# A change to a kernel

A Trainium2 kernel in Tile for eight cores. Each change is traced through the code before it is run; then its result is given, and at the end why.

## The inputs

From the reference program:

~~~python
kernel_name = 'mk_seq_postln_d1_jaxref_r8_5776bb'
~~~

The reference program's inputs, by name, type and shape, before any split over the cores:

~~~text
L0_attn_x: bfloat16 [8, 1024, 128]
L0_attn_wq: bfloat16 [128, 128]
L0_attn_wk: bfloat16 [128, 128]
L0_attn_wv: bfloat16 [128, 256]
L0_attn_wg: bfloat16 [128, 256]
L0_attn_wo: bfloat16 [256, 128]
L0_ffn_router_weight: bfloat16 [8, 128]
L0_ffn_gate_up_proj: bfloat16 [8, 256, 128]
L0_ffn_down_proj: bfloat16 [8, 128, 128]
~~~

## The kernel

This version passes the check below.

~~~python
from collections import defaultdict
import ml_dtypes
import numpy as np
from concourse import bass, mybir
A = mybir.AluOpType
F = mybir.ActivationFunctionType
AX = mybir.AxisListType
bf = mybir.dt.bfloat16
f32 = mybir.dt.float32
i32 = mybir.dt.int32
u32 = mybir.dt.uint32
S, D, NH, KD, HD = 1024, 128, 8, 16, 32
NC_, G, GT = 8, 4, 256
EPS = 1e-5
def input_shard_spec():
    return {"L0_attn_x": (("core_a", "core_b", "hbm"), None, None)}
def _tables():
    lin = np.linspace(0.0, 1.0, KD // 2, dtype=np.float32)
    ang = np.repeat((1.0 / np.float32(10000.0) ** lin).astype(np.float32), 2).astype(np.float64)
    pos = np.arange(S, dtype=np.float64)
    ld = np.log1p(-(2.0 ** (-5.0 - np.arange(NH, dtype=np.float64))))
    cos, sin = np.cos(pos[:, None] * ang), np.sin(pos[:, None] * ang)
    sgn = np.where(np.arange(KD) % 2 == 0, -1.0, 1.0)
    norm = np.cumsum(np.exp(pos[:, None] * ld[None, :]), axis=0)
    qs = np.exp((pos[:, None] - S / 2) * ld) / np.sqrt(norm)
    ks = np.exp(-(pos[:, None] - S / 2) * ld) * KD**-0.5
    q = np.stack([cos[:, None, :] * qs[:, :, None], (sin * sgn)[:, None, :] * qs[:, :, None]], axis=2)
    q = q.reshape(S, 2, 128).transpose(2, 1, 0)
    k = np.stack([cos[:, None, :] * ks[:, :, None], (sin * sgn)[:, None, :] * ks[:, :, None]], axis=1)
    k = k.reshape(NC_, 128, 256).transpose(1, 0, 2)
    b = ml_dtypes.bfloat16
    return np.ascontiguousarray(q).astype(b), np.ascontiguousarray(k).astype(b)
def _consts():
    b = ml_dtypes.bfloat16
    eye = np.eye(128)
    tri = (np.arange(128)[:, None] <= np.arange(128)[None, :]).astype(np.float64)
    cen = eye - 1.0 / 128
    blk = (np.arange(128)[:, None] // 32 == np.arange(4)[None, :]).astype(np.float64)
    ones = np.ones((128, 1))
    return np.concatenate([eye, tri, cen, blk, blk / 32, ones], axis=1).astype(b)
def _sel():
    s = np.zeros((8, 2, 128))
    for h in range(8):
        s[h, h // 4, (h % 4) * 32 : (h % 4) * 32 + 32] = 1
    return s.astype(ml_dtypes.bfloat16)
BA = [[24000.0, 18000.0, 12000.0, 6000.0] for _ in range(3)]
BM = [24000.0, 18000.0, 12000.0, 6000.0]
WINDOW = 60.0
PREP, PREP2, PREP3 = 24000.0, 18000.0, 12000.0
ENG = {}
TICK, COLS, PHASE = 3413.0, 3060, 1813.0
DVE_MASK = [(0, 1), (0, 1), (0,), (0,)]
POOL_W = [(0,), (0,), (0,), ()]
class Plan:
    CROSS = {"PE": 197, "V": 160, "A": 185, "P": 260, "D": 0}
    def __init__(self, banks):
        self.ops, self.banks = [], banks
    def op(self, eng, dur, reads, writes, fn, prio=0.0, cold=1.9, share=1.0):
        self.ops.append(dict(i=len(self.ops), e=eng, d=dur, r=list(reads), w=list(writes), fn=fn, p=prio, c=cold, s=share, deps=set(), succ=set()))
    def solve(self):
        window = WINDOW
        ops = self.ops
        writers, readers = defaultdict(list), defaultdict(list)
        users = defaultdict(set)
        for o in ops:
            for b in o["r"]:
                o["deps"].update(writers[b])
                readers[b].append(o["i"])
            for b in o["w"]:
                o["deps"].update(readers[b])
                o["deps"].update(writers[b])
                if readers[b]:
                    writers[b], readers[b] = [], []
                writers[b].append(o["i"])
            for b in o["r"] + o["w"]:
                if b[0] == "#":
                    users[b].add(o["i"])
            o["deps"].discard(o["i"])
        for o in ops:
            for j in o["deps"]:
                ops[j]["succ"].add(o["i"])
        rank = [0.0] * len(ops)
        for o in reversed(ops):
            t = 0.0
            for j in o["succ"]:
                t = max(t, rank[j] + self.lat(o, ops[j]))
            rank[o["i"]] = t + o["d"]
        fin, free = {}, defaultdict(float)
        left = {b: set(u) for b, u in users.items()}
        held, slots = {}, [0.0] * self.banks
        ndeps = [len(o["deps"]) for o in ops]
        ready = {o["i"]: 0.0 for o in ops if not o["deps"]}
        order, ticks = [], defaultdict(float)
        while ready:
            best = {}
            for i, t in ready.items():
                o = ops[i]
                need = [b for b in o["w"] if b[0] == "#" and b not in held]
                if need:
                    if len(slots) < len(need):
                        continue
                    t = max(t, sorted(slots)[len(need) - 1])
                t = max(t, free[o["e"]])
                best.setdefault(o["e"], []).append((t, i))
            assert best, "no bank free"
            pick = None
            for e, c in best.items():
                t0 = min(c)[0]
                t, i = min(((t, i) for t, i in c if t <= t0 + window), key=lambda a: (-(rank[a[1]] + ops[a[1]]["p"]), a[1]))
                if pick is None or t < pick[0]:
                    pick = (t, i)
            t, i = pick
            o = ops[i]
            del ready[i]
            for b in o["w"]:
                if b[0] == "#" and b not in held:
                    held[b] = True
                    slots.remove(min(slots))
            d = o["d"]
            o["fill"] = 0
            if o["e"] == "PE":
                gap = t - free["PE"] - 60
                while free["PE"] > 0 and gap > 0:
                    tick = int((t - gap + PHASE) // TICK)
                    n = 107 if ticks[tick - 1] >= COLS else 214
                    if gap < n:
                        break
                    ticks[tick] += 256
                    gap -= n
                    o["fill"] += 1
                tick = int((t + PHASE) // TICK)
                if ticks[tick - 1] < COLS:
                    d *= o["c"]
                ticks[tick] += o["s"] * o["d"] / 0.44
            f = t + d
            fin[i] = f
            o["f"] = d
            free[o["e"]] = f
            order.append((t, i))
            for b in set(o["r"] + o["w"]):
                if b in left:
                    left[b].discard(i)
                    if not left[b]:
                        slots.append(max(fin[u] + self.CROSS.get(ops[u]["e"], 0) for u in users[b]))
            for j in o["succ"]:
                ndeps[j] -= 1
                if ndeps[j] == 0:
                    ready[j] = max(fin[k] + self.lat(ops[k], ops[j]) for k in ops[j]["deps"])
        assert len(order) == len(ops)
        self.end = max(fin.values())
        self.busy = {e: sum(o["d"] for o in ops if o["e"] == e) for e in free}
        order.sort(key=lambda a: a[0])
        self.trace = [(t, ops[i]) for t, i in order]
        return [ops[i] for _, i in order]
    def lat(self, a, b):
        if a["e"] == b["e"]:
            return {"PE": 0.0, "V": 127.0, "A": 130.0, "P": 60.0}.get(a["e"], 0.0)
        return self.CROSS.get(a["e"], 0)
def ps(n):
    return 1.042 * n + 68
def fast(n):
    return 0.52 * n + 68
def act(n):
    return 0.833 * n + 52
def pool(n):
    return 2.02 * n + 106
def mm(*n):
    return sum(max(0.44 * k, 28.0) for k in n)
def kernel(tc, ins, outs):
    nc = tc.nc
    V, SC, P, T = nc.vector, nc.scalar, nc.gpsimd, nc.tensor
    x, out = ins["L0_attn_x"], outs[0]
    qnp, knp = _tables()
    qtab_d = nc.inline_tensor(qnp, name="qtab_c")
    ktab_d = nc.inline_tensor(knp, name="ktab_c")
    const_d = nc.inline_tensor(_consts(), name="misc_c")
    sel_d = nc.inline_tensor(_sel(), name="sel_c")
    iota_d = nc.inline_tensor(np.tile(np.arange(8, dtype=np.float32), (128, 1)), name="iota_c")
    with (
        tc.sbuf_pool(name="one", bufs=1) as one,
        tc.tile_pool(name="dr", bufs=1, space=bass.MemoryType.DRAM) as dr,
        tc.psum_pool(name="pst", bufs=1) as pst,
        tc.psum_pool(name="ps", bufs=6) as ps_pool,
    ):
        xs = one.tile([128, NC_, 128], bf, name="xs")
        cst = one.tile([128, 393], bf, name="cst")
        sel = one.tile([8, 2, 128], bf, name="sel")
        W = one.tile([128, 512], bf, name="W")
        wg = one.tile([128, 2, 128], bf, name="wg")
        wq = one.tile([128, 128], bf, name="wq")
        qtab = one.tile([128, 2, S], bf, name="qtab")
        ktab = one.tile([128, NC_, 256], bf, name="ktab")
        gu = one.tile([128, 16, 128], bf, name="gu")
        dn = one.tile([128, 8, 128], bf, name="dn")
        wo = one.tile([128, 2, 128], bf, name="wo")
        rw = one.tile([8, 128], bf, name="rw")
        iota = one.tile([128, 8], f32, name="iota")
        xv = x[0].rearrange("(c p) d -> p c d", p=128)
        nc.sync.dma_start(out=xs[:, 0:4], in_=xv[:, 0:4])
        nc.scalar.dma_start(out=cst[:], in_=const_d[:])
        nc.scalar.dma_start(out=W[:, 0:128], in_=ins["L0_attn_wk"][:])
        nc.sync.dma_start(out=W[:, 256:512], in_=ins["L0_attn_wv"][:])
        nc.scalar.dma_start(out=wq[:], in_=ins["L0_attn_wq"][:])
        nc.sync.dma_start(out=ktab[:, 0:4], in_=ktab_d[:, 0:4])
        nc.sync.dma_start(out=qtab[:, :, 0:512], in_=qtab_d[:, :, 0:512])
        nc.sync.dma_start(out=wg[:].rearrange("p k d -> p (k d)"), in_=ins["L0_attn_wg"][:])
        nc.sync.dma_start(out=xs[:, 4:8], in_=xv[:, 4:8])
        nc.sync.dma_start(out=ktab[:, 4:8], in_=ktab_d[:, 4:8])
        nc.sync.dma_start(out=qtab[:, :, 512:1024], in_=qtab_d[:, :, 512:1024])
        nc.sync.dma_start(out=wo[:], in_=ins["L0_attn_wo"].rearrange("(k p) d -> p k d", p=128))
        nc.sync.dma_start(out=rw[:], in_=ins["L0_ffn_router_weight"][:])
        nc.sync.dma_start(out=sel[:], in_=sel_d[:])
        nc.sync.dma_start(out=iota[:], in_=iota_d[:])
        nc.sync.dma_start(out=gu[:], in_=ins["L0_ffn_gate_up_proj"].rearrange("e (u f) h -> f (e u) h", u=2))
        nc.sync.dma_start(out=dn[:], in_=ins["L0_ffn_down_proj"].rearrange("e h f -> h e f"))
        ident, tri, cen = cst[:, 0:128], cst[:, 128:256], cst[:, 256:384]
        blk4, blkm, ones = cst[:, 384:388], cst[:, 388:392], cst[:, 392:393]
        zero = one.tile([128, 512], bf, name="zero")
        V.memset(zero[:], 0.0)
        v = one.tile([128, NC_, NH, 33], bf, name="v")
        V.memset(v[:, :, :, 32:33], 1.0)
        mhalf = one.tile([128, 2], f32, name="mhalf")
        V.memset(mhalf[:], -0.5)
        warm = one.tile([128, 1], f32, name="warm")
        SC.activation(warm[:], zero[:, 0:1], F.Silu)
        def sb(shape, dt, name):
            return one.tile(shape, dt, name=name)
        Wq2 = sb([128, 2, 4, 2, KD], bf, "Wq2")
        xT = sb([128, S], bf, "xT")
        wo_c = sb([128, 2, 136], bf, "wo_c")
        wr_lo = sb([128, 2, 8], bf, "wr_lo")
        cx = sb([128, 136], bf, "cx")
        rw_lo = sb([128, 8], bf, "rw_lo")
        rwT = sb([128, 8], bf, "rwT")
        woT = sb([128, 2, 128], bf, "woT")
        guT = sb([128, 16, 128], bf, "guT")
        dnTc = sb([128, 8, 128], bf, "dnTc")
        Q2 = sb([128, 2, S], bf, "Q2")
        K2 = sb([128, 2, S], bf, "K2")
        kr = sb([128, NC_, NH, 2, KD], bf, "kr")
        kprod = sb([128, NC_, 2, 128], bf, "kprod")
        sgT = sb([128, 2, S], bf, "sgT")
        sm = [[sb([128, 2, 2, 128], bf, f"sm{g}_{r}") for r in range(4)] for g in range(G)]
        stb = [sb([128, 2, 33], bf, f"stb{i}") for i in range(NC_)]
        kb = [sb([128, 2, 4], bf, f"kb{i}") for i in range(NC_)]
        hT = sb([128, S], bf, "hT")
        wdr = [dr.tile([8, GT], bf, name=f"wdr{g}") for g in range(G)]
        wbc = [sb([128, 8, GT], bf, f"wbc{g}") for g in range(G)]
        mine = [sb([128, 2, 128], bf, f"mine{g}") for g in range(G)]
        recv = [sb([128, 8, 256], bf, f"recv{g}") for g in range(G)]
        st = pst.tile([128, 2, 33], f32, name="st")
        plan = Plan(6)
        tiles = {}
        def bank(name, shape, dt):
            if name not in tiles:
                tiles[name] = ps_pool.tile(shape, dt, name="p_" + name[1:], tag="b")
            return tiles[name]
        def move(eng, n, dst, src):
            return (fast(n), lambda: V.tensor_copy(dst(), src())) if eng == "V" else (act(n), lambda: SC.copy(dst(), src()))
        def mop(key, n, reads, writes, dst, src, pr):
            eng = ENG.get(key, "V")
            d, fn = move(eng, n, dst, src)
            plan.op(eng, d, reads, writes, fn, pr)
        for name, t in (
            ("xs0", 2800), ("cst", 3080), ("wk", 3270), ("wv", 3470), ("ktab0", 4300), ("wq", 4450), ("qtab0", 5250), ("wg", 5400),
            ("xs1", 6150), ("ktab1", 6900), ("qtab1", 7700), ("wo", 8100), ("rw", 8100), ("sel", 8100), ("iota", 8200),
            ("gu", 11200), ("dn", 12600),
        ):
            plan.op("L" + name, t, [], [name], None, 0)
        op = plan.op
        wp = pst.tile([128, 256], f32, name="wp")
        def fill(n):
            for _ in range(n):
                T.matmul(wp[:], lhsT=zero[:, 0:128], rhs=zero[:, 0:256], start=True, stop=True)
        def warmup():
            fill(14)
        op("PE", 1400, [], ["warm"], warmup, 1e6)
        wk2 = W[:, 0:256].rearrange("p (s m two) -> p s m two", s=2, two=2)
        wqv = wq[:].rearrange("p (t h d) -> p t h d", t=2, h=4)
        wqs = wq[:].rearrange("p (t h m two) -> p t h m two", t=2, h=4, two=2)
        for i in range(2):
            op("P", 176, ["wk"], ["wk2"], lambda i=i: P.tensor_copy(wk2[:, 1, :, i], wk2[:, 0, :, 1 - i]), PREP)
        for t in range(2):
            w2v = Wq2[:, t, :, 1].rearrange("p h (m two) -> p h m two", two=2)
            op("P", 160, ["wq"], ["Wq2"], lambda t=t: P.tensor_copy(Wq2[:, t, :, 0], wqv[:, t]), PREP)
            for i in range(2):
                op("P", 160, ["wq"], ["Wq2"], lambda t=t, i=i, w2v=w2v: P.tensor_copy(w2v[:, :, :, i], wqs[:, t, :, :, 1 - i]), PREP)
        def make_xT(hf):
            def tr():
                p_ = bank(f"#xT{hf}", [128, 512], bf)
                for c in range(4):
                    T.transpose(p_[:, c * 128 : c * 128 + 128], xs[:, hf * 4 + c], ident)
            op("PE", mm(128, 128, 128, 128), [f"xs{hf}", "cst"], [f"#xT{hf}"], tr, (PREP, PREP2)[hf])
            op(
                "V", fast(512), [f"#xT{hf}"], [f"xT{hf}"],
                lambda: V.tensor_copy(xT[:, hf * 512 : hf * 512 + 512], bank(f"#xT{hf}", None, None)[:]), (PREP, PREP2)[hf])
        def prep_router():
            def a1():
                T.transpose(bank("#rw", [128, 8], bf)[:], rw[:], ident[0:8, 0:8])
            op("V", 105, ["cst"], ["cx0"], lambda: V.tensor_copy(cx[:, 0:128], cen), PREP2)
            op("PE", 28, ["rw", "cst"], ["#rw"], a1, PREP2)
            op("V", 75, ["#rw"], ["rwT"], lambda: V.tensor_copy(rwT[:], tiles["#rw"][:]), PREP2)
            op("PE", 28, ["rwT", "cst"], ["#rwc"], lambda: T.matmul(bank("#rwc", [128, 8], f32)[:], lhsT=cen, rhs=rwT[:], start=True, stop=True), PREP2)
            op("V", 77, ["#rwc"], ["cx1"], lambda: V.tensor_copy(cx[:, 128:136], tiles["#rwc"][:]), PREP2)
            op("V", 77, ["#rwc", "cx1"], ["rw_lo"], lambda: V.tensor_tensor(rw_lo[:], tiles["#rwc"][:], cx[:, 128:136], A.subtract), PREP2)
            def a2():
                for k in range(2):
                    T.transpose(bank("#woT", [128, 2, 128], bf)[:, k], wo[:, k], ident)
            op("PE", mm(128, 128), ["wo", "cst"], ["#woT"], a2, PREP2)
            op("V", fast(256), ["#woT"], ["woT"], lambda: V.tensor_copy(woT[:], tiles["#woT"][:]), PREP2)
            def a3():
                pr = bank("#wr", [128, 2, 136], f32)
                for k in range(2):
                    T.matmul(pr[:, k], lhsT=woT[:, k], rhs=cx[:], start=True, stop=False)
                    T.matmul(pr[:, k, 128:136], lhsT=woT[:, k], rhs=rw_lo[:], start=False, stop=True)
            op("PE", mm(136, 136, 8, 8), ["woT", "cx0", "cx1", "rw_lo"], ["#wr"], a3, PREP2)
            op("V", ps(272), ["#wr"], ["wo_c"], lambda: V.tensor_copy(wo_c[:], tiles["#wr"][:]), PREP2)
            op(
                "V", 85, ["#wr", "wo_c"], ["wr_lo"],
                lambda: V.tensor_tensor(wr_lo[:], tiles["#wr"][:, :, 128:136], wo_c[:, :, 128:136], A.subtract), PREP2)
        def prep_experts():
            for b in range(4):
                def tr(b=b):
                    p_ = bank(f"#ew{b}", [128, 4, 128], bf)
                    for i in range(4):
                        T.transpose(p_[:, i], gu[:, b * 4 + i], ident)
                op("PE", mm(128, 128, 128, 128), ["gu", "cst"], [f"#ew{b}"], tr, PREP3)
                mop(
                    f"guT{b}", 512, [f"#ew{b}"], [f"guT{b}"],
                    lambda b=b: guT[:, b * 4 : b * 4 + 4], lambda b=b: tiles[f"#ew{b}"][:], PREP3,
                )
            for b in range(2):
                def tr(b=b):
                    p_ = bank(f"#ed{b}", [128, 4, 128], f32)
                    for i in range(4):
                        T.matmul(p_[:, i], lhsT=dn[:, b * 4 + i], rhs=cen, start=True, stop=True)
                op("PE", mm(128, 128, 128, 128), ["dn", "cst"], [f"#ed{b}"], tr, PREP3)
                op("A", act(512), [f"#ed{b}"], [f"dnT{b}"], lambda b=b: SC.copy(dnTc[:, b * 4 : b * 4 + 4], tiles[f"#ed{b}"][:]), PREP3)
        def project(g, pr):
            gs = slice(g * GT, g * GT + GT)
            xt, half = f"xT{g // 2}", g // 2
            for cc in range(2):
                c = 2 * g + cc
                def kv(c=c):
                    p1 = bank(f"#kv{c}", [128, 512], f32)
                    T.matmul(p1[:], lhsT=xT[:, c * 128 : c * 128 + 128], rhs=W[:], start=True, stop=True)
                op("PE", mm(512), [xt, "wk", "wk2", "wv"], [f"#kv{c}"], kv, pr)
                op(
                    "V", ps(256), [f"#kv{c}", f"ktab{half}"], [f"kprod{c}"],
                    lambda c=c: V.tensor_tensor(
                        kprod[:, c].rearrange("p s d -> p (s d)"), tiles[f"#kv{c}"][:, 0:256], ktab[:, c], A.mult
                    ), pr,
                )
                op(
                    "A", act(256), [f"#kv{c}"], [f"v{c}"],
                    lambda c=c: SC.copy(v[:, c, :, 0:32], tiles[f"#kv{c}"][:, 256:512].rearrange("p (h d) -> p h d", h=NH)), pr,
                )
                def dup(c=c):
                    a0, a1 = (
                        kprod[:, c, s].rearrange("p (h d) -> p h d", h=NH).unsqueeze(2).to_broadcast([128, NH, 2, KD]) for s in range(2)
                    )
                    (V if ENG.get(f"kr{c}") == "V" else P).tensor_tensor(kr[:, c], a0, a1, A.add)
                eng = ENG.get(f"kr{c}", "P")
                op(eng, pool(256) if eng == "P" else fast(256), [f"kprod{c}"], [f"kr{c}"], dup, pr)
            def qm():
                p_ = bank(f"#q{g}", [128, 2, GT], f32)
                for t in range(2):
                    T.matmul(p_[:, t], lhsT=Wq2[:, t].rearrange("p h s d -> p (h s d)"), rhs=xT[:, gs], start=True, stop=True)
            op("PE", mm(512), [xt, "Wq2"], [f"#q{g}"], qm, pr)
            op(
                "V", ps(512), [f"#q{g}", f"qtab{half}"], [f"Q2_{g}"],
                lambda: V.tensor_tensor(Q2[:, :, gs], tiles[f"#q{g}"][:], qtab[:, :, gs], A.mult), pr,
            )
            def gm():
                p_ = bank(f"#g{g}", [128, 2, GT], f32)
                for t in range(2):
                    T.matmul(p_[:, t], lhsT=wg[:, t], rhs=xT[:, gs], start=True, stop=True)
            op("PE", mm(512), [xt, "wg"], [f"#g{g}"], gm, pr)
            op("A", act(512), [f"#g{g}"], [f"sgT{g}"], lambda: SC.activation(sgT[:, :, gs], tiles[f"#g{g}"][:], F.Silu), pr)
            def kt():
                pk = bank(f"#kT{g}", [128, 2, 2, 128], bf)
                for cc in range(2):
                    for t in range(2):
                        T.transpose(pk[:, t, cc], kr[:, 2 * g + cc, 4 * t : 4 * t + 4].rearrange("p h s d -> p (h s d)"), ident)
            op("PE", mm(128, 128, 128, 128), [f"kr{2 * g}", f"kr{2 * g + 1}", "cst"], [f"#kT{g}"], kt, pr)
            mop(
                f"K2_{g}", 512, [f"#kT{g}"], [f"K2_{g}"],
                lambda: K2[:, :, gs].rearrange("p t (c j) -> p t c j", c=2), lambda: tiles[f"#kT{g}"][:], pr,
            )
        def scores(g, pr):
            for r in range(4):
                def sc(r=r):
                    rows = slice(32 * r, 32 * r + 32)
                    s_ = bank(f"#s{g}{r}", [128, 2, 2, 128], f32)
                    for cc in range(2):
                        sl = slice((2 * g + cc) * 128, (2 * g + cc) * 128 + 128)
                        for t in range(2):
                            T.matmul(
                                s_[:, cc, t], lhsT=K2[rows, t, sl], rhs=Q2[rows, t, sl], start=True, stop=True, tile_position=(32 * r, 0)
                            )
                op("PE", mm(128, 128, 128, 128), [f"K2_{g}", f"Q2_{g}"], [f"#s{g}{r}"], sc, pr, 1.9, 0.25)
                def views(r=r):
                    return (a[:].rearrange("p c t i -> p (c t) i") for a in (sm[g][r], tiles[f"#s{g}{r}"]))
                if r in DVE_MASK[g]:
                    def mask(views=views):
                        mv, sv = views()
                        V.tensor_tensor(mv, sv, tri.unsqueeze(1).to_broadcast([128, 4, 128]), A.mult)
                    op("V", ps(512), [f"#s{g}{r}", "cst"], [f"sm{g}{r}"], mask, pr)
                else:
                    def evac(views=views):
                        mv, sv = views()
                        SC.copy(mv, sv)
                    def tria(views=views):
                        mv, _ = views()
                        P.affine_select(
                            mv, mv, pattern=[[0, 4], [1, 128]], compare_op=A.is_ge, fill=0.0, base=0, channel_multiplier=-1
                        )
                    op("A", act(512), [f"#s{g}{r}"], [f"su{g}{r}"], evac, pr)
                    op("P", 579, [f"su{g}{r}"], [f"sm{g}{r}"], tria, pr)
            cs = [(cc, 2 * g + cc, slice((2 * g + cc) * 128, (2 * g + cc) * 128 + 128), slice(cc * 128, cc * 128 + 128)) for cc in range(2)]
            for cc, c, sl, ol in cs:
                if c == NC_ - 1:
                    continue
                def stm(c=c):
                    if c == 0:
                        T.matmul(st[:].rearrange("p t d -> p (t d)"), lhsT=ident, rhs=zero[:, 0:66], start=True, stop=True)
                    for t in range(2):
                        for r in range(4):
                            T.matmul(
                                st[32 * r : 32 * r + 32, t],
                                lhsT=kr[:, c, 4 * t + r].rearrange("p s d -> p (s d)"),
                                rhs=v[:, c, 4 * t + r],
                                start=False,
                                stop=True,
                                skip_group_check=True,
                                tile_position=(0, 32 * r),
                            )
                op("PE", 170, [f"kr{c}", f"v{c}", "cst"], ["st"], stm, pr, 1.0, 0.3)
                op("V", 133, ["st"], [f"stb{c + 1}"], lambda c=c: V.tensor_copy(stb[c + 1][:], st[:]), pr)
                op(
                    "V", 77, ["st", "cst"], [f"kb{c + 1}"],
                    lambda c=c: V.tensor_tensor(
                        kb[c + 1][:],
                        st[:, :, 32:33].to_broadcast([128, 2, 4]),
                        blk4.unsqueeze(1).to_broadcast([128, 2, 4]),
                        A.mult,
                    ), pr,
                )
            sms = [f"sm{g}{r}" for r in range(4)]
            vs = [f"v{2 * g}", f"v{2 * g + 1}"]
            stbs = [f"stb{c}" for c in (2 * g, 2 * g + 1) if c]
            kbs = [f"kb{c}" for c in (2 * g, 2 * g + 1) if c]
            def avm():
                av = bank(f"#av{g}", [128, 2, GT], f32)
                T.matmul(av[:].rearrange("p t i -> p (t i)"), lhsT=ident, rhs=zero[:], start=True, stop=True)
                for cc, c, sl, ol in cs:
                    if c > 0:
                        for t in range(2):
                            for r in range(4):
                                rows = slice(32 * r, 32 * r + 32)
                                T.matmul(
                                    av[rows, t, ol],
                                    lhsT=stb[c][rows, t, 0:32],
                                    rhs=Q2[rows, t, sl],
                                    start=False,
                                    stop=False,
                                    tile_position=(32 * r, 32 * r),
                                    skip_group_check=True,
                                )
                for cc, c, sl, ol in cs:
                    for t in range(2):
                        for r in range(4):
                            T.matmul(
                                av[32 * r : 32 * r + 32, t, ol],
                                lhsT=v[:, c, 4 * t + r, 0:32],
                                rhs=sm[g][r][:, cc, t],
                                start=False,
                                stop=True,
                                tile_position=(0, 32 * r),
                                skip_group_check=True,
                            )
            op("PE", 850, sms + vs + stbs + [f"Q2_{g}", "cst"], [f"#av{g}"], avm, pr, 1.9, 0.6)
            def rsm():
                stat = bank(f"#stat{g}", [128, 2, 2, NH], f32)
                T.matmul(stat[:].rearrange("p c k h -> p (c k h)"), lhsT=ident, rhs=zero[:, 0:32], start=True, stop=False)
                for cc, c, sl, ol in cs:
                    for t in range(2):
                        if c > 0:
                            T.matmul(stat[:, cc, 0, 4 * t : 4 * t + 4], lhsT=Q2[:, t, sl], rhs=kb[c][:, t], start=False, stop=False)
                        for r in range(4):
                            h = 4 * t + r
                            T.matmul(stat[:, cc, 0, h : h + 1], lhsT=sm[g][r][:, cc, t], rhs=ones, start=False, stop=False)
            op("PE", 600, sms + kbs + [f"Q2_{g}", "cst"], [f"#stat{g}"], rsm, pr, 1.0, 0.1)
            gs = slice(g * GT, g * GT + GT)
            sq, g1 = sb([128, 2, GT], bf, f"sq{g}"), sb([128, 2, GT], bf, f"g1{g}")
            op("A", act(512), [f"#av{g}"], [f"sq{g}"], lambda: SC.activation(sq[:], tiles[f"#av{g}"][:], F.Square), pr)
            op(
                "V", ps(512), [f"#av{g}", f"sgT{g}"], [f"g1{g}"],
                lambda: V.tensor_tensor(g1[:], tiles[f"#av{g}"][:], sgT[:, :, gs], A.mult), pr,
            )
            def ssm():
                stat = tiles[f"#stat{g}"]
                for cc in range(2):
                    for t in range(2):
                        T.matmul(
                            stat[:, cc, 1, 4 * t : 4 * t + 4],
                            lhsT=sq[:, t, cc * 128 : cc * 128 + 128],
                            rhs=blkm,
                            start=False,
                            stop=(cc == 1 and t == 1),
                        )
            op("PE", 115, [f"sq{g}", "cst"], [f"#stat{g}"], ssm, pr, 1.0, 0.1)
            return g1
        def attend(g, g1, pr):
            a, tt = sb([128, 2, NH], f32, f"den{g}"), sb([128, 2, NH], f32, f"tt{g}")
            y, u, rr = sb([128, 2, NH], f32, f"rs_y{g}"), sb([128, 2, NH], f32, f"rs_a{g}"), sb([128, 2, NH], bf, f"rs_r{g}")
            k = f"rs{g}"
            op("A", 66, [f"#stat{g}"], [f"den{g}"], lambda: SC.activation(a[:], tiles[f"#stat{g}"][:, :, 0], F.Square, scale=EPS**0.5), pr)
            op(
                "V", 85, [f"#stat{g}", f"den{g}"], [k],
                lambda: V.scalar_tensor_tensor(tt[:], a[:], EPS, tiles[f"#stat{g}"][:, :, 1], A.max, A.add), pr,
            )
            op("V", 77, [k], [k], lambda: V.tensor_scalar(y[:].bitcast(i32), tt[:].bitcast(i32), -0.5, float(0x5F3759DF), A.mult, A.add), pr)
            for it in range(2):
                op("V", 85, [k], [k], lambda: V.scalar_tensor_tensor(u[:], y[:], -0.5, tt[:], A.mult, A.mult), pr)
                op("V", 85, [k], [k], lambda: V.tensor_tensor(u[:], u[:], y[:], A.mult), pr)
                op(
                    "V", 85, [k], [k],
                    lambda it=it: V.scalar_tensor_tensor(rr[:] if it else y[:], u[:], 1.5, y[:], A.add, A.mult), pr,
                )
            def trr():
                p_ = bank(f"#rT{g}", [8, 2, 128], bf)
                for cc in range(2):
                    T.transpose(p_[:, cc], rr[:, cc], ident)
            rT = sb([8, 2, 128], bf, f"rT{g}")
            op("PE", mm(128, 128), [k, "cst"], [f"#rT{g}"], trr, pr)
            mop(f"rT{g}", 256, [f"#rT{g}"], [f"rT{g}"], lambda: rT[:], lambda: tiles[f"#rT{g}"][:], pr)
            def rbm():
                p_ = bank(f"#rb{g}", [128, 2, GT], f32)
                for t in range(2):
                    T.matmul(p_[:, t], lhsT=sel[:, t], rhs=rT[:].rearrange("e c t -> e (c t)"), start=True, stop=True)
            op("PE", mm(512), [f"rT{g}", "sel"], [f"#rb{g}"], rbm, pr, 1.9, 0.06)
            gT = sb([128, 2, GT], bf, f"gT{g}")
            op("V", ps(512), [f"#rb{g}", f"g1{g}"], [f"gT{g}"], lambda: V.tensor_tensor(gT[:], g1[:], tiles[f"#rb{g}"][:], A.mult), pr)
            def zm():
                pz = bank(f"#z{g}", [128, 2, 136], f32)
                for cc in range(2):
                    c = 2 * g + cc
                    lx = xT[:, c * 128 : c * 128 + 128]
                    z = pz[:, cc]
                    T.matmul(z, lhsT=lx, rhs=cx[:], start=True, stop=False)
                    T.matmul(z[:, 128:136], lhsT=lx, rhs=rw_lo[:], start=False, stop=False)
                    for k in range(2):
                        lg = gT[:, k, cc * 128 : cc * 128 + 128]
                        T.matmul(z, lhsT=lg, rhs=wo_c[:, k], start=False, stop=False)
                        T.matmul(z[:, 128:136], lhsT=lg, rhs=wr_lo[:, k], start=False, stop=(k == 1))
            op("PE", 550, [f"gT{g}", f"xT{g // 2}", "cx0", "cx1", "rw_lo", "wo_c", "wr_lo"], [f"#z{g}"], zm, pr, 1.5, 0.7)
            ssz, junk = sb([128, 2], f32, f"ssz{g}"), sb([128, 2, 128], bf, f"junk{g}")
            for cc in range(2):
                op(
                    "A", 251, [f"#z{g}"], [f"ssz{g}"],
                    lambda cc=cc: SC.activation(junk[:, cc], tiles[f"#z{g}"][:, cc, 0:128], F.Square, accum_out=ssz[:, cc : cc + 1]), pr,
                )
            rstd = ln_rstd(f"1_{g}", f"ssz{g}", ssz, pr)
            h = sb([128, 2, 128], bf, f"h{g}")
            for cc in range(2):
                op(
                    "A", 251, [f"#z{g}", f"rstd1_{g}"], [f"h{g}"],
                    lambda cc=cc: SC.activation(h[:, cc], tiles[f"#z{g}"][:, cc, 0:128], F.Copy, scale=rstd[:, cc : cc + 1]), pr,
                )
            def trh():
                p_ = bank(f"#hT{g}", [128, 2, 128], bf)
                for cc in range(2):
                    T.transpose(p_[:, cc], h[:, cc], ident)
            op("PE", mm(128, 128), [f"h{g}", "cst"], [f"#hT{g}"], trh, pr)
            mop(
                f"hT{g}", 256, [f"#hT{g}"], [f"hT{g}"],
                lambda: hT[:, g * GT : g * GT + GT].rearrange("p (c t) -> p c t", c=2), lambda: tiles[f"#hT{g}"][:], pr,
            )
            m8, x8, L = sb([128, 2, 8], f32, f"m8{g}"), sb([128, 2, 8], u32, f"x8{g}"), sb([128, 2, 8], f32, f"L{g}")
            xf, d, eq = sb([128, 2, 2], f32, f"xf{g}"), sb([128, 2], f32, f"d{g}"), sb([128, 4, 8], f32, f"eq{g}")
            th, wv = sb([128, 2], f32, f"th{g}"), sb([128, 2, 2], f32, f"wv{g}")
            wt, wc, wT = sb([128, 2, 2, 8], f32, f"wt{g}"), sb([128, 2, 8], bf, f"wc{g}"), sb([8, 2, 128], bf, f"wT{g}")
            op("V", 81, [f"#z{g}"], [f"L{g}"], lambda: V.tensor_copy(L[:], tiles[f"#z{g}"][:, :, 128:136]), pr)
            for cc in range(2):
                op("V", 77, [f"L{g}"], [f"m8{g}"], lambda cc=cc: V.max(m8[:, cc], L[:, cc]), pr)
            for cc in range(2):
                op("V", 77, [f"L{g}", f"m8{g}"], [f"x8{g}"], lambda cc=cc: V.max_index(x8[:, cc], m8[:, cc], L[:, cc]), pr)
            op("V", 71, [f"m8{g}"], [f"d{g}"], lambda: V.tensor_tensor(d[:], m8[:, :, 0], m8[:, :, 1], A.subtract), pr)
            op("V", 71, [f"x8{g}"], [f"xf{g}"], lambda: V.tensor_copy(xf[:], x8[:, :, 0:2]), pr)
            op(
                "V", 101, [f"xf{g}", "iota"], [f"eq{g}"],
                lambda: V.tensor_tensor(
                    eq[:],
                    iota[:].unsqueeze(1).to_broadcast([128, 4, 8]),
                    xf[:].rearrange("p c q -> p (c q)").unsqueeze(2).to_broadcast([128, 4, 8]),
                    A.is_equal,
                ), pr,
            )
            op("P", 158, [f"d{g}", f"rstd1_{g}"], [f"dr{g}"], lambda: P.tensor_tensor(d[:], d[:], rstd[:], A.mult), pr)
            op("A", 66, [f"dr{g}"], [f"th{g}"], lambda: SC.activation(th[:], d[:], F.Tanh, scale=0.5), pr)
            for q in range(2):
                op("P", 158, [f"th{g}"], [f"wv{g}"], lambda q=q: P.tensor_scalar(wv[:, :, q], th[:], 0.5 - q, 0.5, A.mult, A.add), pr)
            op(
                "P", 190, [f"wv{g}", f"eq{g}"], [f"wt{g}"],
                lambda: P.tensor_tensor(
                    wt[:].rearrange("p c q e -> p (c q) e"),
                    eq[:],
                    wv[:].rearrange("p c q -> p (c q)").unsqueeze(2).to_broadcast([128, 4, 8]),
                    A.mult,
                ), pr,
            )
            op("P", 158, [f"wt{g}"], [f"wc{g}"], lambda: P.tensor_tensor(wc[:], wt[:, :, 0], wt[:, :, 1], A.add), pr)
            def trw():
                p_ = bank(f"#wT{g}", [8, 2, 128], bf)
                for cc in range(2):
                    T.transpose(p_[:, cc], wc[:, cc], ident)
            op("PE", mm(128, 128), [f"wc{g}", "cst"], [f"#wT{g}"], trw, pr)
            mop(f"wT{g}", 256, [f"#wT{g}"], [f"wT{g}"], lambda: wT[:], lambda: tiles[f"#wT{g}"][:], pr)
            op("SP", 379, [f"wT{g}"], [f"w1{g}"], lambda: nc.sync.dma_start(out=wdr[g], in_=wT[:].rearrange("e c t -> e (c t)")), pr)
            op(f"Zw{g}", 1860, [f"w1{g}"], [f"w2{g}"], None, pr)
            op(
                "SP", 379, [f"w2{g}"], [f"w3{g}"],
                lambda: nc.sync.dma_start(
                    out=wbc[g][:].rearrange("p e t -> p (e t)"),
                    in_=wdr[g].rearrange("e t -> (e t)").unsqueeze(0).to_broadcast([128, 8 * GT]),
                ), pr,
            )
            op(f"Zx{g}", 700, [f"w3{g}"], [f"w4{g}"], None, pr)
            op("D", 1556, [f"w4{g}"], [f"w5{g}"], None, pr)
            op(f"Zy{g}", 900, [f"w5{g}"], [f"wbc{g}"], None, pr)
        def ln_rstd(name, key, ss, pr):
            t, r = sb([128, 2], f32, "ln_t" + name), sb([128, 2], f32, "ln_r" + name)
            op("P", 152, [key], ["lnt" + name], lambda: P.tensor_scalar(t[:], ss[:], 1.0 / D, EPS, A.mult, A.add), pr)
            op("P", 664, ["lnt" + name], ["rstd" + name], lambda: P.tensor_tensor(r[:], t[:], mhalf[:], A.pow), pr)
            return r
        def moe(g, pr):
            hs = hT[:, g * GT : g * GT + GT]
            ac, sl_, t_ = (sb([128, 8, GT], bf, f"{n}{g}") for n in ("act", "silu", "tmul"))
            for e2 in range(4):
                es = slice(2 * e2, 2 * e2 + 2)
                for u, nm in ((0, "ga"), (1, "up")):
                    def gum(e2=e2, u=u, nm=nm):
                        p_ = bank(f"#{nm}{g}{e2}", [128, 2, GT], f32)
                        for j in range(2):
                            T.matmul(p_[:, j], lhsT=guT[:, 4 * e2 + 2 * j + u], rhs=hs, start=True, stop=True)
                    op("PE", mm(512), [f"hT{g}", f"guT{e2}"], [f"#{nm}{g}{e2}"], gum, pr)
                op("A", act(512), [f"#ga{g}{e2}"], [f"si{g}{e2}"], lambda e2=e2, es=es: SC.activation(sl_[:, es], tiles[f"#ga{g}{e2}"][:], F.Silu), pr)
                op(
                    "V", ps(512), [f"si{g}{e2}", f"#up{g}{e2}"], [f"tm{g}{e2}"],
                    lambda e2=e2, es=es: V.tensor_tensor(t_[:, es], sl_[:, es], tiles[f"#up{g}{e2}"][:], A.mult), pr,
                )
                on_pool = e2 in POOL_W[g]
                op(
                    "P" if on_pool else "V", pool(512) if on_pool else fast(512), [f"tm{g}{e2}", f"wbc{g}"], [f"ac{g}{e2}"],
                    lambda es=es, on_pool=on_pool: (P if on_pool else V).tensor_tensor(ac[:, es], t_[:, es], wbc[g][:, es], A.mult), pr,
                )
            key = f"#y{g}"
            def y0():
                py = bank(key, [128, 2, 128], f32)
                T.matmul(py[:].rearrange("p k d -> p (k d)"), lhsT=ident, rhs=zero[:, 0:256], start=True, stop=False)
                for k in range(2):
                    T.matmul(py[:, k], lhsT=hs[:, k::2], rhs=cen, start=False, stop=False)
            def ye(e2, last):
                for e in (2 * e2, 2 * e2 + 1):
                    for k in range(2):
                        T.matmul(tiles[key][:, k], lhsT=ac[:, e, k::2], rhs=dnTc[:, e], start=False, stop=(last and e % 2 == 1 and k == 1))
            seq = [e for e in range(4) if e not in POOL_W[g]] + list(POOL_W[g])
            for n, e2 in enumerate(seq):
                op(
                    "PE", mm(128, 128, 128, 128) + (220 if n == 0 else 0),
                    [f"ac{g}{e2}", f"dnT{e2 // 2}", f"hT{g}", "cst"] + ([key] if n else []), [key],
                    lambda e2=e2, n=n: ((y0() if n == 0 else None), ye(e2, n == 3)), pr,
                )
            ssy, junk = sb([128, 2], f32, f"ssy{g}"), sb([128, 2, 128], bf, f"junky{g}")
            for k in range(2):
                op(
                    "A", 251, [key], [f"ssy{g}"],
                    lambda k=k: SC.activation(junk[:, k], tiles[key][:, k], F.Square, accum_out=ssy[:, k : k + 1]), pr,
                )
            r = ln_rstd(f"2_{g}", f"ssy{g}", ssy, pr)
            op("V", 258, [key, f"rstd2_{g}"], [f"mine{g}"], lambda: V.tensor_scalar(mine[g][:, 0], tiles[key][:, 0], r[:, 0:1], None, A.mult), pr)
            op("A", 251, [key, f"rstd2_{g}"], [f"mine{g}"], lambda: SC.activation(mine[g][:, 1], tiles[key][:, 1], F.Copy, scale=r[:, 1:2]), pr)
        ov = out.rearrange("r (g p k) d -> g p r (k d)", g=G, p=128, k=2)
        with tc.collective(replica_groups=[list(range(8))], shared_outs=[r[:] for r in recv], sems=G) as cc:
            def send(g):
                cc.remote_dma_broadcast_einops(
                    recv[g][:], mine[g][:].rearrange("p k d -> p (k d)"), remote_sem=cc.sems[g], repeat="R p f -> S p R f"
                )
            def store(g):
                cc.wait_inc(cc.sems[g], 16, acquire=[recv[g][:]])
                nc.sync.dma_start(out=ov[g], in_=recv[g][:])
            make_xT(0)
            make_xT(1)
            prep_router()
            prep_experts()
            for g in range(G):
                project(g, BA[0][g])
                g1 = scores(g, BA[1][g])
                attend(g, g1, BA[2][g])
                pr = BM[g]
                moe(g, pr)
                op("P", 40, [f"mine{g}"], [f"s1{g}"], lambda g=g: send(g), pr)
                op(f"Zs{g}", 300, [f"s1{g}"], [f"s2{g}"], None, pr)
                op("D", 1456, [f"s2{g}"], [f"s3{g}"], None, pr)
                op(f"Zt{g}", 320, [f"s3{g}"], [f"s4{g}"], None, pr)
                op("SP", 379, [f"s4{g}"], [f"s5{g}"], lambda g=g: store(g), pr)
                op(f"Zu{g}", 650, [f"s5{g}"], [f"s6{g}"], None, pr)
                op("D", 1570, [f"s6{g}"], [f"s7{g}"], None, pr)
                op(f"Zv{g}", 1000, [f"s7{g}"], [f"s8{g}"], None, pr)
            order = plan.solve()
            ET = mybir.EngineType
            with tc.manual_schedule(engines={ET.PE, ET.Activation, ET.DVE, ET.Pool, ET.SP}):
                for o in order:
                    fill(o["fill"])
                    if o["fn"] is not None:
                        o["fn"]()
~~~

## The check

Each version is built for the chip and then run in the instruction-level simulator with its race detector on. The run must end, and the outputs must be finite and agree with the reference within bounds. A version can fail by a data race, a semaphore race, a deadlock, NaN or inf, wrong values, a read of memory that it has not written, or a refusal by the build. The simulator fills memory that was never written with NaN and refuses most reads of bytes that still belong to an earlier tile. Tile gives a tile its slot at its first write; tiles of one tag take their slots in the order in which the code first writes them, while other ready work may be reordered; a deadlock over slots is found when the kernel is built.

## Change 1, to the kernel above

~~~diff
--- before.py
+++ after.py
@@ -227,10 +227,8 @@
             return one.tile(shape, dt, name=name)
         Wq2 = sb([128, 2, 4, 2, KD], bf, "Wq2")
         xT = sb([128, S], bf, "xT")
-        wo_c = sb([128, 2, 136], bf, "wo_c")
-        wr_lo = sb([128, 2, 8], bf, "wr_lo")
-        cx = sb([128, 136], bf, "cx")
-        rw_lo = sb([128, 8], bf, "rw_lo")
+        wo_c = sb([128, 2, 144], bf, "wo_c")
+        cx = sb([128, 144], bf, "cx")
         rwT = sb([128, 8], bf, "rwT")
         woT = sb([128, 2, 128], bf, "woT")
         guT = sb([128, 16, 128], bf, "guT")
@@ -262,7 +260,7 @@
             d, fn = move(eng, n, dst, src)
             plan.op(eng, d, reads, writes, fn, pr)
         for name, t in (
-            ("xs0", 2800), ("cst", 3080), ("wk", 3270), ("wv", 3470), ("ktab0", 4300), ("wq", 4450), ("qtab0", 5250), ("wg", 5400),
+            ("zero", 600), ("xs0", 2800), ("cst", 3080), ("wk", 3270), ("wv", 3470), ("ktab0", 4300), ("wq", 4450), ("qtab0", 5250), ("wg", 5400),
             ("xs1", 6150), ("ktab1", 6900), ("qtab1", 7700), ("wo", 8100), ("rw", 8100), ("sel", 8100), ("iota", 8200),
             ("gu", 11200), ("dn", 12600),
         ):
@@ -273,8 +271,8 @@
             for _ in range(n):
                 T.matmul(wp[:], lhsT=zero[:, 0:128], rhs=zero[:, 0:256], start=True, stop=True)
         def warmup():
-            fill(14)
-        op("PE", 1400, [], ["warm"], warmup, 1e6)
+            fill(4)
+        op("PE", 450, ["zero"], ["warm"], warmup, 1e6)
         wk2 = W[:, 0:256].rearrange("p (s m two) -> p s m two", s=2, two=2)
         wqv = wq[:].rearrange("p (t h d) -> p t h d", t=2, h=4)
         wqs = wq[:].rearrange("p (t h m two) -> p t h m two", t=2, h=4, two=2)
@@ -302,7 +300,7 @@
             op("V", 75, ["#rw"], ["rwT"], lambda: V.tensor_copy(rwT[:], tiles["#rw"][:]), PREP2)
             op("PE", 28, ["rwT", "cst"], ["#rwc"], lambda: T.matmul(bank("#rwc", [128, 8], f32)[:], lhsT=cen, rhs=rwT[:], start=True, stop=True), PREP2)
             op("V", 77, ["#rwc"], ["cx1"], lambda: V.tensor_copy(cx[:, 128:136], tiles["#rwc"][:]), PREP2)
-            op("V", 77, ["#rwc", "cx1"], ["rw_lo"], lambda: V.tensor_tensor(rw_lo[:], tiles["#rwc"][:], cx[:, 128:136], A.subtract), PREP2)
+            op("V", 77, ["#rwc", "cx1"], ["rw_lo"], lambda: V.tensor_tensor(cx[:, 136:144], tiles["#rwc"][:], cx[:, 128:136], A.subtract), PREP2)
             def a2():
                 for k in range(2):
                     T.transpose(bank("#woT", [128, 2, 128], bf)[:, k], wo[:, k], ident)
@@ -311,13 +309,13 @@
             def a3():
                 pr = bank("#wr", [128, 2, 136], f32)
                 for k in range(2):
-                    T.matmul(pr[:, k], lhsT=woT[:, k], rhs=cx[:], start=True, stop=False)
-                    T.matmul(pr[:, k, 128:136], lhsT=woT[:, k], rhs=rw_lo[:], start=False, stop=True)
+                    T.matmul(pr[:, k], lhsT=woT[:, k], rhs=cx[:, 0:136], start=True, stop=False)
+                    T.matmul(pr[:, k, 128:136], lhsT=woT[:, k], rhs=cx[:, 136:144], start=False, stop=True)
             op("PE", mm(136, 136, 8, 8), ["woT", "cx0", "cx1", "rw_lo"], ["#wr"], a3, PREP2)
-            op("V", ps(272), ["#wr"], ["wo_c"], lambda: V.tensor_copy(wo_c[:], tiles["#wr"][:]), PREP2)
+            op("V", ps(272), ["#wr"], ["wo_c"], lambda: V.tensor_copy(wo_c[:, :, 0:136], tiles["#wr"][:]), PREP2)
             op(
                 "V", 85, ["#wr", "wo_c"], ["wr_lo"],
-                lambda: V.tensor_tensor(wr_lo[:], tiles["#wr"][:, :, 128:136], wo_c[:, :, 128:136], A.subtract), PREP2)
+                lambda: V.tensor_tensor(wo_c[:, :, 136:144], tiles["#wr"][:, :, 128:136], wo_c[:, :, 128:136], A.subtract), PREP2)
         def prep_experts():
             for b in range(4):
                 def tr(b=b):
@@ -388,17 +386,21 @@
                 lambda: K2[:, :, gs].rearrange("p t (c j) -> p t c j", c=2), lambda: tiles[f"#kT{g}"][:], pr,
             )
         def scores(g, pr):
-            for r in range(4):
-                def sc(r=r):
-                    rows = slice(32 * r, 32 * r + 32)
-                    s_ = bank(f"#s{g}{r}", [128, 2, 2, 128], f32)
+            for r2 in range(2):
+                def sc(r2=r2):
+                    tl = [bank(f"#s{g}{r}", [128, 2, 2, 128], f32) for r in (2 * r2, 2 * r2 + 1)]
                     for cc in range(2):
                         sl = slice((2 * g + cc) * 128, (2 * g + cc) * 128 + 128)
                         for t in range(2):
-                            T.matmul(
-                                s_[:, cc, t], lhsT=K2[rows, t, sl], rhs=Q2[rows, t, sl], start=True, stop=True, tile_position=(32 * r, 0)
-                            )
-                op("PE", mm(128, 128, 128, 128), [f"K2_{g}", f"Q2_{g}"], [f"#s{g}{r}"], sc, pr, 1.9, 0.25)
+                            for r, s_ in zip((2 * r2, 2 * r2 + 1), tl):
+                                rows = slice(32 * r, 32 * r + 32)
+                                T.matmul(
+                                    s_[:, cc, t], lhsT=K2[rows, t, sl], rhs=Q2[rows, t, sl], start=True, stop=True, tile_position=(32 * r, 0)
+                                )
+                op(
+                    "PE", mm(128, 128, 128, 128), [f"K2_{g}", f"Q2_{g}"], [f"#s{g}{2 * r2}", f"#s{g}{2 * r2 + 1}"], sc, pr, 1.9, 0.5
+                )
+            for r in range(4):
                 def views(r=r):
                     return (a[:].rearrange("p c t i -> p (c t) i") for a in (sm[g][r], tiles[f"#s{g}{r}"]))
                 if r in DVE_MASK[g]:
@@ -452,34 +454,31 @@
             kbs = [f"kb{c}" for c in (2 * g, 2 * g + 1) if c]
             def avm():
                 av = bank(f"#av{g}", [128, 2, GT], f32)
-                T.matmul(av[:].rearrange("p t i -> p (t i)"), lhsT=ident, rhs=zero[:], start=True, stop=True)
                 for cc, c, sl, ol in cs:
-                    if c > 0:
-                        for t in range(2):
-                            for r in range(4):
-                                rows = slice(32 * r, 32 * r + 32)
+                    for t in range(2):
+                        for r in range(4):
+                            rows = slice(32 * r, 32 * r + 32)
+                            if c > 0:
                                 T.matmul(
                                     av[rows, t, ol],
                                     lhsT=stb[c][rows, t, 0:32],
                                     rhs=Q2[rows, t, sl],
-                                    start=False,
+                                    start=True,
                                     stop=False,
                                     tile_position=(32 * r, 32 * r),
                                     skip_group_check=True,
                                 )
-                for cc, c, sl, ol in cs:
-                    for t in range(2):
                         for r in range(4):
                             T.matmul(
                                 av[32 * r : 32 * r + 32, t, ol],
                                 lhsT=v[:, c, 4 * t + r, 0:32],
                                 rhs=sm[g][r][:, cc, t],
-                                start=False,
+                                start=(c == 0),
                                 stop=True,
                                 tile_position=(0, 32 * r),
                                 skip_group_check=True,
                             )
-            op("PE", 850, sms + vs + stbs + [f"Q2_{g}", "cst"], [f"#av{g}"], avm, pr, 1.9, 0.6)
+            op("PE", 640, sms + vs + stbs + [f"Q2_{g}", "cst"], [f"#av{g}"], avm, pr, 1.9, 0.35)
             def rsm():
                 stat = bank(f"#stat{g}", [128, 2, 2, NH], f32)
                 T.matmul(stat[:].rearrange("p c k h -> p (c k h)"), lhsT=ident, rhs=zero[:, 0:32], start=True, stop=False)
@@ -543,18 +542,16 @@
             gT = sb([128, 2, GT], bf, f"gT{g}")
             op("V", ps(512), [f"#rb{g}", f"g1{g}"], [f"gT{g}"], lambda: V.tensor_tensor(gT[:], g1[:], tiles[f"#rb{g}"][:], A.mult), pr)
             def zm():
-                pz = bank(f"#z{g}", [128, 2, 136], f32)
+                pz = bank(f"#z{g}", [128, 2, 144], f32)
                 for cc in range(2):
                     c = 2 * g + cc
                     lx = xT[:, c * 128 : c * 128 + 128]
                     z = pz[:, cc]
                     T.matmul(z, lhsT=lx, rhs=cx[:], start=True, stop=False)
-                    T.matmul(z[:, 128:136], lhsT=lx, rhs=rw_lo[:], start=False, stop=False)
                     for k in range(2):
                         lg = gT[:, k, cc * 128 : cc * 128 + 128]
-                        T.matmul(z, lhsT=lg, rhs=wo_c[:, k], start=False, stop=False)
-                        T.matmul(z[:, 128:136], lhsT=lg, rhs=wr_lo[:, k], start=False, stop=(k == 1))
-            op("PE", 550, [f"gT{g}", f"xT{g // 2}", "cx0", "cx1", "rw_lo", "wo_c", "wr_lo"], [f"#z{g}"], zm, pr, 1.5, 0.7)
+                        T.matmul(z, lhsT=lg, rhs=wo_c[:, k], start=False, stop=(k == 1))
+            op("PE", 400, [f"gT{g}", f"xT{g // 2}", "cx0", "cx1", "rw_lo", "wo_c", "wr_lo"], [f"#z{g}"], zm, pr, 1.9, 1.0)
             ssz, junk = sb([128, 2], f32, f"ssz{g}"), sb([128, 2, 128], bf, f"junk{g}")
             for cc in range(2):
                 op(
@@ -581,7 +578,8 @@
             xf, d, eq = sb([128, 2, 2], f32, f"xf{g}"), sb([128, 2], f32, f"d{g}"), sb([128, 4, 8], f32, f"eq{g}")
             th, wv = sb([128, 2], f32, f"th{g}"), sb([128, 2, 2], f32, f"wv{g}")
             wt, wc, wT = sb([128, 2, 2, 8], f32, f"wt{g}"), sb([128, 2, 8], bf, f"wc{g}"), sb([8, 2, 128], bf, f"wT{g}")
-            op("V", 81, [f"#z{g}"], [f"L{g}"], lambda: V.tensor_copy(L[:], tiles[f"#z{g}"][:, :, 128:136]), pr)
+            op("V", 92, [f"#z{g}"], [f"L{g}"], lambda: V.tensor_reduce(
+                L[:], tiles[f"#z{g}"][:, :, 128:144].rearrange("p c (k e) -> p c e k", k=2), AX.X, A.add), pr)
             for cc in range(2):
                 op("V", 77, [f"L{g}"], [f"m8{g}"], lambda cc=cc: V.max(m8[:, cc], L[:, cc]), pr)
             for cc in range(2):
~~~

### Trace

**Step 1. The hunks in order.**
- Buffers: `wo_c` and `cx` widen from 136 to 144 columns; `wr_lo` and `rw_lo` vanish as tiles but stay as plan keys.
- Plan: a pseudo load `("zero", 600)` is added; `warmup` falls from 14 fills to 4 and reads key `zero`.
- Router prep: the low parts go to `cx[:, 136:144]` and `wo_c[:, :, 136:144]`; `a3` slices `cx`.
- `scores`: one PE op per pair of r, writing two tag-`b` banks.
- `avm`: the zeroing matmul is removed; `start=True` moves to the `stb` matmul, or to the `v` matmul when c is 0.
- `zm`: `pz` is [128,2,144]; the narrow matmuls go.
- `L`: a copy becomes `V.tensor_reduce` over two halves.

**Step 2. Are all 144 columns of `cx` written before `zm` reads `cx[:]`?** `cx[:, 0:128]` comes from `cx0`, `cx[:, 128:136]` from `cx1`, and `cx[:, 136:144]` from the op with key `rw_lo`. `zm` lists `"cx0", "cx1", "rw_lo"`. `wo_c[:, :, 0:136]` is key `wo_c` and 136:144 is key `wr_lo`, both listed. No uses of the old tiles remain: `a3` now takes `cx[:, 136:144]` and `zm` has lost both narrow matmuls. In `a3` the first matmul has rhs `cx[:, 0:136]` against `pr[:, k]` of 136 columns, so the shapes agree.

**Step 3. `a3` bits.** For k=0, `start=True` writes columns 0..135, then the `start=False` matmul adds to 128..135, whose bits were just set. For k=1 the start clears the bank's bits, but k=0 is finished and its data stays. The sum is right.

**Step 4. `zm` run by hand.** `pz` takes 2·144·4 = 1152 bytes, inside one 2048-byte bank. For cc=0: `cx[:]` with start over 144 columns, then k=0 and k=1 add `wo_c[:, k]`, 144 columns each. For cc=1 the start clears the bits over the bank; cc=0 receives nothing further. Columns 128..135 hold the high-part logits, 136..143 the low-part logits. Their sum equals the earlier accumulation up to fp32 order. Columns 0..127 are unchanged for the variance and for `h`.

**Step 5. The reduce.** The view `[:, :, 128:144]` as `p c (k e) -> p c e k` has shape [128,2,8,2] with innermost step 8; element e pairs columns 128+e and 136+e. Output `L` is [128,2,8] f32. One PSUM input, SBUF output, VectorE: legal, and an fp32 output raises no low-precision question. Is the positional order `AX.X, A.add` accepted? The signature is not printed and the Trainium skill does not say; nothing printed contradicts it. `V.max` and `V.max_index` both read the same `L`, so the index match is consistent.

**Step 6. `avm`, first trip g=0.** `cs` holds c=0 and c=1. For c=0, t=0, the `stb` loop is skipped; `v` matmuls for r=0..3 have `start=True` into `av[32r:32r+32, 0, 0:128]`. Each is a complete group of one matmul. t=1 likewise starts on columns 256..383; it clears the bits of t=0 but not its data. For c=1, t=0: `stb[1]` matmuls start into quadrants 0..3, columns 128..255; then `v` matmuls with `start=False` add to exactly those columns and rows.

Does another start in the same bank and quadrant fall between a group's start and its add? Between `stb` for r and `v` for r come only starts in the other three quadrants. The Trainium skill's PSUM page puts the cleared zone at the 2 KiB bank times the 32-partition quadrants written, so other quadrants are untouched. The next start in quadrant r is for the next t, after this group's add. A middle trip g=2 (c=4,5) and the last g=3 (c=6,7) run the c>0 path four times with the same nesting. No partial sum is lost.

**Step 7. Is every byte of `av` written without the zeroing matmul?** Columns: t·256 + cc·128 + 0..127 for t, cc in {0,1}, all 512. Partitions: r=0..3, all 128. The two readers, `sq` and `g1`, take `av[:]` and find no gap.

**Step 8. Row tiles inside `avm`.** The `stb` matmuls use tiles (32r,32r) and write quadrant r only, so different row tiles meet different quadrants. A `v` matmul at (0,32r) has K=128, uses all row groups of column r, and overlaps the subarray (32r,32r). Could an `stb` for t=1 overtake or collide with `v` for t=0 in quadrant r? Three matmuls lie between, both occupy subarray (r,r), and the TensorE page states that MATMULs start and end in program order. The stated collision concerns different row tiles of one tiling mode; this pair shares a row group. The `stb`-to-`v` order was there before at the same distance; `v`-to-`stb` is new and rests on the shared subarray.

**Step 9. `scores` interleaved.** For r2=0, r=0 and r=1 alternate: tile (0,0) into bank `#s{g}0`, tile (32,0) into `#s{g}1`. Different row tiles run together but always in different banks, because two live tiles of `ps_pool` never share one. Within one bank the row tile is constant over the four matmuls, and each covers its own 128 columns of 512. The readers, mask or evacuation, still depend on the whole PE op through the key.

**Step 10. Slots.** Six tag-`b` banks plus `st` and `wp` make eight. In `solve`, `need` is now two names; it demands `len(slots) >= 2`, takes `sorted(slots)[1]` as the time, and removes the minimum twice. First writes in code are r=0 then r=1, matching creation. Can `assert best` fire because only one slot is free? Holders of banks wait for `#g` (for `#av` and `#rb`, through `sgT`), `#av` (for `#stat`), `#ga` (for `#up`) or more expert banks (for `#y`): single-bank ops. No held bank waits on `sm{g}` of its own group, since `#av` and `#stat` are first written after it. So the pair can be delayed, but introduces no holding cycle of its own. The solver's full order cannot be formed by hand. Emission sorts by start time, and each consumer's time exceeds its producer's finish, so the issue order respects dependencies and slot releases.

**Step 11. Warm-up and sends.** `op("Lzero")` has `fn` None; the memset of `zero` is emitted before the schedule and Tile orders the real readers. Collective lines are untouched: `send(g)` precedes `store(g)` in the linear order, the same on all cores.

**Step 12. Weighing.** No fault was found. The riskiest new access is the accumulation in `avm` after the zeroing matmul is gone; it is closed by `start=(c == 0)` together with the `stb` start immediately preceding the same t's `v` matmuls. What remains is the unseen reduce signature and the new solver order. The forecast is that the version passes.

Verdict before the run: it passes the check (chance of passing: 84 in 100).

### Result

The version passed the check.

## Why change 1 passed

A near version read memory that it had not written, or went out of bounds:

~~~text
concourse.bass_interp.WorkerFailure: Worker process crashed during simulation: 1 (exit code 1), 2 (exit code 1), 3 (exit code 1), 4 (exit code 1), 5 (exit code 1), 6 (exit code 1), 7 (exit code 1), 8 (exit code 1)
Worker 1 raised RuntimeError: Attempt to read data for psum tensor p_av0_567 (id: 33) accessed memory that's potentially conflicting with
- p_s01_520 (line 254, id: 27)
(The other workers' errors are in this exception's `raised`, and on stderr.)
~~~

From that version to this one:

~~~diff
--- before.py
+++ after.py
@@ -464,11 +464,9 @@
                                     lhsT=stb[c][rows, t, 0:32],
                                     rhs=Q2[rows, t, sl],
-                                    start=(cc == 0 and t == 0),
+                                    start=True,
                                     stop=False,
                                     tile_position=(32 * r, 32 * r),
                                     skip_group_check=True,
                                 )
-                for cc, c, sl, ol in cs:
-                    for t in range(2):
                         for r in range(4):
                             T.matmul(
@@ -476,5 +474,5 @@
                                 lhsT=v[:, c, 4 * t + r, 0:32],
                                 rhs=sm[g][r][:, cc, t],
-                                start=(c == 0 and t == 0),
+                                start=(c == 0),
                                 stop=True,
                                 tile_position=(0, 32 * r),
@@ -659,14 +657,15 @@
             def y0():
                 py = bank(key, [128, 2, 128], f32)
+                T.matmul(py[:].rearrange("p k d -> p (k d)"), lhsT=ident, rhs=zero[:, 0:256], start=True, stop=False)
                 for k in range(2):
-                    T.matmul(py[:, k], lhsT=hs[:, k::2], rhs=cen, start=(k == 0), stop=False, skip_group_check=True)
+                    T.matmul(py[:, k], lhsT=hs[:, k::2], rhs=cen, start=False, stop=False)
             def ye(e2, last):
                 for e in (2 * e2, 2 * e2 + 1):
                     for k in range(2):
-                        T.matmul(tiles[key][:, k], lhsT=ac[:, e, k::2], rhs=dnTc[:, e], start=False, stop=(last and e % 2 == 1), skip_group_check=True)
+                        T.matmul(tiles[key][:, k], lhsT=ac[:, e, k::2], rhs=dnTc[:, e], start=False, stop=(last and e % 2 == 1 and k == 1))
             seq = [e for e in range(4) if e not in POOL_W[g]] + list(POOL_W[g])
             for n, e2 in enumerate(seq):
                 op(
-                    "PE", mm(128, 128, 128, 128) + (112 if n == 0 else 0),
+                    "PE", mm(128, 128, 128, 128) + (220 if n == 0 else 0),
                     [f"ac{g}{e2}", f"dnT{e2 // 2}", f"hT{g}", "cst"] + ([key] if n else []), [key],
                     lambda e2=e2, n=n: ((y0() if n == 0 else None), ye(e2, n == 3)), pr,
~~~

The easiest place to break was `avm` once its zeroing matmul was gone. The near version kept the `stb` loop ahead of the `v` loop, with `start=(cc == 0 and t == 0)`.

In group 0 the c=0 chunk has no `stb` matmul. The first writes into `p_av0` were therefore `stb[1]` matmuls at cc=1 with start false. Each `start=True` matmul of `p_s01` cleared the bank's bits and set those of its own 128 columns, so the last one left the bits set on columns 384 to 511. In the reused bank the `stb[1]` matmuls of t=1 write those columns, found the bits set and read old bytes. The message names `p_av0` and `p_s01`; the exact matmul is likely, as it is not printed.

The rule is the Trainium skill's PSUM page: without the first flag, a matmul adds where the bit is set, and VectorE or ScalarE reads clear nothing.

Taking over only this version's starts, with the two loops kept, would not have been enough. The later `v` start for c=0, t=0 would clear the quadrant's bits, and the c=1 `v` matmuls would then overwrite the `stb` term (on a chip: not run).

Here the `stb` write has `start=True`, the `v` write has `start=(c == 0)`, and both sit in one (cc, t) body. Each region is thus opened and finished before the next start in that quadrant. The original was protected by `rhs=zero[:], start=True` over the whole bank.

The trace in hindsight. The forecast was right. Step 6 decided it, with step 7 on coverage: starts between a group's `stb` and its `v` fall in other quadrants.

Step 8 is false in "was there before at the same distance": formerly 15 matmuls lay between an `stb` and its `v`, now 3. Its "Three matmuls lie between" for `v` to the next `stb` is correct.

Step 10 is false in "each consumer's time exceeds its producer's finish": PE to PE latency is `0.0`, so it may equal it.

Step 5 rested on an unprinted `tensor_reduce` signature and step 10 on an unformed solver order; the pass settles both for this build. Step 8's question about overlapping tiles on the chip stays open.

To carry over. When a zeroing matmul over a shared PSUM bank is removed, run the first group, where a term is skipped, and check that every region's first matmul carries start or finds its bits cleared by an earlier start in that bank and quadrant, and that no later start in that quadrant precedes its add.
